# A change to a kernel

A Trainium2 kernel in raw Bass. Each change is traced through the code before it is run; then its result is given, and at the end why.

## The inputs

From the reference program:

~~~python
kernel_name = 'mk_perceiver_d1_seqx_r2_ac9f15'
~~~

The reference program's inputs, by name, type and shape:

~~~text
x: float32 [1, 256, 2048]
ctx_4096: float32 [1, 25088, 2048]
L0_attn_Wq: float32 [2048, 64, 32]
L0_attn_bq: float32 [64, 32]
L0_attn_Wk: float32 [2048, 64, 8]
L0_attn_bk: float32 [64, 8]
L0_attn_Wv: float32 [2048, 64, 8]
L0_attn_bv: float32 [64, 8]
L0_ffn_W_base: float32 [2048, 2048]
L0_ffn_b_base: float32 [2048]
L0_ffn_W_gate: float32 [8, 2048]
L0_ffn_A: float32 [8, 16, 2048]
L0_ffn_B: float32 [8, 2048, 16]
~~~

## The kernel

This version passes the check below. Parts that the changes do not touch are left out, as marked.

~~~python
from contextlib import ExitStack
import concourse.bass as bass
from concourse import mybir
F32 = mybir.dt.float32
U32 = mybir.dt.uint32
ALU = mybir.AluOpType
ACT = mybir.ActivationFunctionType
AX = mybir.AxisListType
F32R = mybir.dt.float32r
BF16 = mybir.dt.bfloat16
P = 128
BANK = 512
LN_EPS = 1e-5
LOWEST = -3.0e38
RING = 2
X_RING = 4
X0_BANKS = (0, 1, 6, 7)
PLAIN_BANK = 2
SCORE_BANK = 2
MID_BANK = 4
OUT_BANK = 6
def perceiver_block(nc, x, ctx, wq, bq, wk, bk, wv, bv, w_base, b_base, w_gate, lora_a, lora_b, out):
    _, TOK, DIM = x.shape
    KEYS = ctx.shape[1]
    DH, HEADS = bq.shape
    KVH = bk.shape[1]
    REP = HEADS // KVH
    EXPERTS, RANK, _ = lora_a.shape
    OUTF = w_base.shape[0]
    TT = TOK // P
    DC = DIM // P
    KB = 512
    KT = KB // P
    NB = KEYS // KB
    PIECES = 4
    QKC = DH * KVH
    ER = EXPERTS * RANK
    AG = ER + EXPERTS
    SCALE = 1.0 / float(DH) ** 0.5
    FB = OUTF // KB
    OCT = P // 8
    SQ = 32
    QR = P // SQ
    QF = DIM // QR
    RG = KB // SQ
    HALF = QF // 2
    CH = DC // 2
    RING_CH = 4
    RING_TR = 4
    LEAD = 3
    AHEAD = 3
    assert TT == 2 and QKC == BANK and ER == P and NB * KB == KEYS and NB % 2 == 1 and DIM == PIECES * BANK
    X_GROUPS = TT * DC // 4
    G_X0 = 0
    G_PT = G_X0 + X_GROUPS
    G_X1 = G_PT + TT * NB
    G_A = G_X1 + X_GROUPS
    G_GATE = G_A + DC // 4
    G_SUM = G_GATE + 1
    G_GSUM = G_SUM + 1
    G_OC = G_GSUM + 1
    X_START = (G_X0, G_X1)
    H_V = 0
    B_STEP = 8
    H_B = H_V + 2 * TT + B_STEP
    def h_att(o):
        return H_V + 2 * TT + o + (DC // 4 if o >= B_STEP else 0)
    PC = QKC // P
    BASE_W = FB * DC
    ALL_W = BASE_W + FB * PC
    PRE_W = DC
    STEP_W = 3
    MORE_W = BASE_W + RING_CH
    assert OCT * STEP_W == BASE_W - PRE_W
    def by_pool(w):
        return w < BASE_W and w % 4 == 3
    def users_before(w):
        return w + 1 - (RING_CH if w < MORE_W else 2 * RING_CH)
    def dve_splits(w):
        return DC * NB + sum(not by_pool(k) for k in range(w + 1))
    def pool_splits(w):
        return sum(by_pool(k) for k in range(w + 1))
    with ExitStack() as stack:
        def sem(name):
            return stack.enter_context(nc.semaphore(name))
        cursor = [(nc.sbuf_base + 63) // 64 * 64]
        def room(size):
            at = cursor[0]
            cursor[0] += (size + 31) // 32 * 32
            assert cursor[0] <= nc.sbuf_usable_end
            return at
        def put(at, name, shape, dt=F32):
            return nc.alloc_sbuf_tensor_at(name, shape, dt, offset=at)
        def sb(name, shape, dt=F32):
            size = 4
            for n in shape[1:]:
                size *= n
            return put(room(size), name, shape, dt)
        KIB = 1024
# ... lines 100 to 186 left out
        def late(name, shape, dt=F32):
            size = 4
            for n in shape[1:]:
                size *= n
            at = late_at[0]
            late_at[0] += (size + 31) // 32 * 32
            assert late_at[0] <= late_end
            return put(at, name, shape, dt)
# ... lines 195 to 223 left out
        ps = stack.enter_context(nc.psum_tensor("ps", [P, 8, BANK], F32))
        qk_dram = nc.dram_tensor("qk_dram", (2, 3, KVH, TOK, DH), BF16)
        wq_dram = nc.dram_tensor("wq_dram", (DIM, QKC), F32)
        wt_dram = nc.dram_tensor("wt_dram", (DC, P, OUTF), F32)
        wp_dram = nc.dram_tensor("wp_dram", (PC, P, OUTF), F32)
# ... lines 229 to 239 left out
        group_done = sem("group_done")
        hi_drained = sem("hi_drained")
# ... lines 242 to 244 left out
        nat_hi_ready = sem("nat_hi_ready")
        nat_ready = [sem(f"nat_ready{j}") for j in range(PIECES)]
        chunk_transposed = sem("chunk_transposed")
        chunk_hi = sem("chunk_hi")
        chunk_split = sem("chunk_split")
        chunk_used = sem("chunk_used")
        dve_step = sem("dve_step")
        var_ready = sem("var_ready")
        std_ready = sem("std_ready")
        xhat_ready = sem("xhat_ready")
        scores_ready = sem("scores_ready")
        blkmax_ready = sem("blkmax_ready")
        max_ready = sem("max_ready")
        probs_ready = sem("probs_ready")
        alpha_ready = sem("alpha_ready")
        denom_scaled = sem("denom_scaled")
        denom_ready = sem("denom_ready")
        out_ready = sem("out_ready")
        acc_updated = sem("acc_updated")
        x_again = sem("x_again")
        win_loaded = sem("win_loaded")
        win_turned = sem("win_turned")
        win_half = sem("win_half")
        win_summed = sem("win_summed")
        wt_stored = [sem(f"wt_stored{k}") for k in range(5)]
        w_rows_loaded = [sem(f"w_rows_loaded{j}") for j in range(PIECES)]
        base_loaded = [sem(f"base_loaded{j}") for j in range(RING_TR)]
        pool_split = sem("pool_split")
        w_used = sem("w_used")
        qkv_done = sem("qkv_done")
        qk_part1 = sem("qk_part1")
        qk_rested = sem("qk_rested")
        qk_part2 = sem("qk_part2")
        qk_split = sem("qk_split")
        v_copied = [sem(f"v_copied{t}") for t in range(TT)]
        v_zeroed = sem("v_zeroed")
        qk_stored = sem("qk_stored")
        qk_back = sem("qk_back")
        a_loaded = sem("a_loaded")
        b_loaded = sem("b_loaded")
        gate_loaded = sem("gate_loaded")
        att_scores = sem("att_scores")
        att_maxed = sem("att_maxed")
        att_shifted = sem("att_shifted")
        att_exped = sem("att_exped")
        att_out = sem("att_out")
        att_recip = sem("att_recip")
        att_normed = sem("att_normed")
        att_back = sem("att_back")
        a_summed = sem("a_summed")
        base_first = sem("base_first")
        base_kept = [sem(f"base_kept{t}") for t in range(TT)]
        o_kept = sem("o_kept")
        oc_ready = sem("oc_ready")
        router_kept = sem("router_kept")
        x1b_ready = sem("x1b_ready")
        x1_summed = sem("x1_summed")
        router_done = sem("router_done")
        gate_max = sem("gate_max")
        gate_exped = sem("gate_exped")
        hw_ready = sem("hw_ready")
        hwt_done = sem("hwt_done")
        hwt_ready = sem("hwt_ready")
        base_done = sem("base_done")
        y_ready = sem("y_ready")
        stored = sem("stored")
        x_dram = x[0].rearrange("(t p) d -> p t d", p=P)
        out_dram = out[0].rearrange("(t p) d -> p t d", p=P)
        wk_rows = wk.rearrange("(a c i) d h -> a i c (d h)", a=QR, i=SQ)
        wv_rows = wv.rearrange("(a c i) d h -> a i c (d h)", a=QR, i=SQ)
        wq_rows = wq_dram.rearrange("(a c i) n -> a i c n", a=QR, i=SQ)
        def w_hi(w):
            return (more_hi if w >= MORE_W and w // RING_CH % 2 else ch_hi)[:, w % RING_CH, :]
        def w_lo(w):
            return (more_lo if w >= MORE_W and w // RING_CH % 2 else ch_lo)[:, w % RING_CH, :]
        class Turn:
            def __init__(self, i, step, off=0):
                self.i, self.step, self.off, self.parity = i, step, off, (1 + step) % 2
                self.first = isinstance(i, int) and i < 0
                self.last = isinstance(i, int) and 2 * i + 1 + step == NB - 1
                self.over = isinstance(i, int) and 2 * i + 1 + step == NB
                self.second = isinstance(i, int) and 2 * i + 1 + step == 1
            def times(self, n, plus=0):
                if isinstance(self.i, int):
                    return n * (2 * self.i + 1 + self.step) + plus
                return self.i * (2 * n) + n * (2 * self.off + 1 + self.step) + plus
        def x0_part(part, k):
            return part[:, k // TT * 4:k // TT * 4 + 4, k % TT * P:(k % TT + 1) * P]
        def piece_of(v, by_tiles):
            return (v % PIECES, v // PIECES) if by_tiles else (v // TT, v % TT)
        def out_bank(v, by_tiles):
            return SCORE_BANK + v - PIECES if by_tiles and v >= PIECES else OUT_BANK + v % 2
        FIRST = Turn(-1, 1)
        START = (Turn(0, 0), Turn(0, 1))
        PAIRS = (NB - 3) // 2
        WQ_PAIRS = DC // 2
        LAST_M = PAIRS - WQ_PAIRS
        assert LAST_M == OUTF // P - 1
        REST = (Turn(PAIRS, 0), Turn(PAIRS, 1))
        PIECE_AFTER = {5: 0, 7: 1, 9: 2, 11: 3, 13: 4, 15: 5}
        LATE_AFTER = {1: 6, 3: 7}
        def in_pairs(eng, work):
            with eng.Fori(1, WQ_PAIRS) as i:
                for step in range(2):
                    work(Turn(i, step))
        def in_w_pairs(eng, work):
            with eng.Fori(0, PAIRS - WQ_PAIRS) as m:
                for step in range(2):
                    work(Turn(m, step, WQ_PAIRS), m)
        block = stack.enter_context(nc.Block())
        @block.sync
        def _(sp):
            def load_rows(j, src):
                sp.dma_start(raw[:, j % 2], src).then_inc(raw_loaded[j], 16)
            def ctx_rows(row0, j):
                return ctx[0, bass.ds(row0, KB), j * BANK:(j + 1) * BANK].rearrange("(t p) d -> p t d", p=P)
            def load_quarters(h, src, to=quart, done=quart_loaded):
                for a in range(QR):
                    sp.dma_start(to[a * SQ:(a + 1) * SQ, h], src(a)).then_inc(done[h], 16)
            def ctx_quarter(row0, h):
                return lambda a: ctx[0, bass.ds(row0, KB), a * QF + h * HALF:a * QF + (h + 1) * HALF].rearrange(
                    "(r j) x -> j r x", j=SQ)
            def load_in_chunks(to, src, a, done):
                sp.dma_start(to.rearrange("p (c a i) -> p a c i", a=QR, i=SQ)[:, a],
                             src[:, a * QF:(a + 1) * QF].rearrange("p (c i) -> p c i", i=SQ)).then_inc(done, 16)
            def load_win(m):
                for a in range(QR):
                    sp.dma_start(win[a * SQ:(a + 1) * SQ],
                                 w_base[bass.ds(m * P, P), a * QF:(a + 1) * QF].rearrange("(r j) x -> j r x", j=SQ)
                                 ).then_inc(win_loaded, 16)
            def store_turned(m, k):
                sp.wait_ge(win_turned, m * 5 + k + 1)
                if k < 4:
                    to, of = wt_dram[4 * k:4 * k + 4, :, bass.ds(m * P, P)], stages[k % 2]
                else:
                    to, of = wp_dram[:, :, bass.ds(m * P, P)], stage2
                sp.dma_start(to.rearrange("c p o -> p c o"), of[:].rearrange("p (c o) -> p c o", c=4)).then_inc(wt_stored[k], 16)
            for t in range(TT):
                for half in range(2):
                    cols = slice(half * DIM // 2, (half + 1) * DIM // 2)
                    sp.dma_start(x_in[:, t, cols], x_dram[:, t, cols]).then_inc(x_loaded[t][half], 16)
            for h in range(2):
                load_quarters(h, ctx_quarter(0, h), quart0, quart0_loaded)
            load_quarters(0, ctx_quarter(KB, 0))
            for j in range(2):
                load_rows(j, ctx_rows(0, j))
            load_quarters(1, ctx_quarter(KB, 1))
            for j in range(2):
                sp.wait_ge(nat_ready[j], 1)
                load_rows(j + 2, ctx_rows(0, j + 2))
            def next_quarters(turn, h, src):
                sp.wait_ge(chunk_transposed, turn.times(DC, CH * (h + 1)))
                load_quarters(h, src)
            def next_block(turn, m=None):
                step = turn.step if m is not None else None
                quarter = ctx_quarter
                next_quarters(turn, 0, quarter(turn.times(KB, KB), 0))
                if step == 1:
                    store_turned(m, 3)
                for j in range(2):
                    sp.wait_ge(nat_ready[j + 2], turn.times(1))
                    load_rows(j, ctx_rows(turn.times(KB), j))
                if step == 0:
                    store_turned(m, 0)
                next_quarters(turn, 1, quarter(turn.times(KB, KB), 1))
                if step == 0:
                    store_turned(m, 1)
                for j in range(2):
                    sp.wait_ge(nat_ready[j], turn.times(1, 1))
                    load_rows(j + 2, ctx_rows(turn.times(KB), j + 2))
                    if j == 0 and step == 1:
                        store_turned(m, 4)
                if step == 0:
                    store_turned(m, 2)
                if step == 1:
                    for k in (3, 4):
                        sp.wait_ge(wt_stored[k], m * 16 + 16)
                    load_win(m + 1)
            for turn in START:
                next_block(turn)
            in_pairs(sp, next_block)
            sp.wait_ge(wq_stored, 16 * DC)
            load_win(0)
            in_w_pairs(sp, next_block)
            def load_expert(e):
                sp.dma_start(b_nat[:, :, e * RANK:(e + 1) * RANK],
                             lora_b[e].rearrange("(o p) r -> p o r", p=P)).then_inc(b_loaded, 16)
            next_block(REST[0], LAST_M)
            for e in range(EXPERTS // 2):
                load_expert(e)
            def load_w_rows(j, src):
                for a in range(QR):
                    sp.dma_start(w_rows[j][a * SQ:(a + 1) * SQ], src[a][:, 4 * j:4 * j + 4, :]).then_inc(w_rows_loaded[j], 16)
            last_row0 = REST[1].times(KB)
            sp.wait_ge(chunk_transposed, DC * (NB - 1) + CH)
            store_turned(LAST_M, 3)
            for j in range(2):
                sp.wait_ge(nat_ready[j + 2], NB - 1)
                load_rows(j, ctx_rows(last_row0, j))
            sp.dma_start(x_nat[:], x_dram).then_inc(x_again, 16)
            for e in range(EXPERTS // 2, EXPERTS):
# ... lines 446 to 470 left out
            def store_qk(n, w, of):
                for t in range(TT):
                    sp.wait_ge(qk_split, TT * n + t + 1)
                    sp.dma_start(qk_dram[w, :, :, t * P:(t + 1) * P].rearrange("s g m d -> m (s g) d"),
                                 of[:, t].rearrange("p s (g d) -> p (s g) d", d=DH)).then_inc(qk_stored, 16)
            def heads_back(w, to, parts):
                sp.wait_ge(qk_stored, TT * (2 - w) * 16)
                for k, part in enumerate(parts):
                    for t in range(TT):
                        at = P // TT * t + KVH * k
                        sp.dma_start(to[at:at + KVH], qk_dram[w, part, :, t * P:(t + 1) * P]).then_inc(qk_back, 16)
# ... lines 482 to 499 left out
        def _(pool):
# ... lines 501 to 512 left out
            def lo_piece(j, ready):
                pool.wait_ge(nat_hi_ready, ready)
                for t in range(KT):
                    last = pool.tensor_tensor(nat_lo[:, j, t], raw[:, j % 2, t], nat_hi[:, j, t].bitcast(F32), ALU.subtract)
                last.then_inc(nat_ready[j], 1)
            def split_block(turn, pieces=range(PIECES)):
                for j in pieces:
                    lo_piece(j, turn.times(PIECES, j + 1))
# ... lines 521 to 538 left out
            def sum_win(m):
                pool.wait_ge(win_turned, m * 5 + 4)
                pool.tensor_tensor(win4[:, :, 0], win4[:, :, 0], win4[:, :, 1], ALU.add).then_inc(win_half, 1)
                pool.tensor_tensor(win4[:, :, 2], win4[:, :, 2], win4[:, :, 3], ALU.add).then_inc(win_half, 1)
                pool.wait_ge(win_half, m * 2 + 2)
                pool.wait_ge(wt_stored[2], m * 16 + 16)
                pool.tensor_tensor(stage[:], win4[:, :, 0], win4[:, :, 2], ALU.add).then_inc(win_summed, 1)
            def w_pair(turn, m):
                if turn.step == 1:
                    sum_win(m)
                split_block(turn)
# ... lines 550 to 566 left out
                else:
                    pool.wait_ge(chunk_split, dve_splits(w - RING_TR))
                pool.dma_start(tr[:, w % RING_TR, :], of).then_inc(base_loaded[w % RING_TR], 16)
            def lo_base(w):
                pool.wait_ge(chunk_hi, DC * NB + w + 1)
                pool.tensor_tensor(w_lo(w), tr[:, w % RING_TR, :], w_hi(w).bitcast(F32),
                                   ALU.subtract).then_inc(pool_split, 1)
            for w in range(RING_TR):
                load_base(w)
            pool.wait_ge(xhat_ready, 2 * TT)
            pool.wait_ge(lo_drained, G_A)
            def sums(src, out, rows, before):
                quads = src[rows].rearrange("p (n j) -> p n j", j=REP)
                first, second = half_sum[0][rows], half_sum[1][rows]
                pool.tensor_tensor(first, quads[:, :, 0], quads[:, :, 1], ALU.add).then_inc(a_summed, 1)
                pool.tensor_tensor(second, quads[:, :, 2], quads[:, :, 3], ALU.add).then_inc(a_summed, 1)
                pool.wait_ge(a_summed, before + 2)
                for c in range(PC):
                    cols = slice(c * P, (c + 1) * P)
                    to = out[rows, cols].rearrange("p (a b g) -> p b a g", a=QR, b=PC)
                    pool.tensor_tensor(to, first[:, cols].rearrange("p (b a g) -> p b a g", a=QR, b=PC),
                                       second[:, cols].rearrange("p (b a g) -> p b a g", a=QR, b=PC),
                                       ALU.add).then_inc(a_summed, 1)
                pool.wait_ge(a_summed, before + 2 + PC)
            pool.wait_ge(gate_loaded, 16 * QR)
            sums(side_rows, gate_sum, slice(64, 64 + EXPERTS), 0)
            pool.wait_ge(a_loaded, 16 * QR)
            sums(a_nat, a_sum, slice(0, P), 2 + PC)
            lo_base(3)
            for w in range(RING_TR, 2 * RING_TR):
                load_base(w)
            pool.wait_ge(qkv_done, 3 * TT)
            pool.memset(v_t[:, :, :, :], 0.0).then_inc(v_zeroed, 1)
            pool.wait_ge(v_zeroed, 1)
            for j in range(2):
                pool.memset(v_t[DH * j:DH * (j + 1), :, :, (KVH + 1) * j + KVH], 1.0).then_inc(v_zeroed, 1)
            pool.wait_ge(v_zeroed, 3)
            def add_bias(piece):
                t, cols = piece // FB, slice(piece % FB * KB, (piece % FB + 1) * KB)
                if piece == 0:
                    pool.wait_ge(bias_loaded, 4 * 16)
                    pool.wait_ge(group_done, G_GSUM + 1)
                pool.tensor_tensor(x2_b[:, t, cols], acc[:, t, cols], b_base_all[:, cols], ALU.add).then_inc(x1b_ready, 1)
            for w in range(2 * RING_TR, ALL_W):
                load_base(w)
                if by_pool(w - 3):
                    lo_base(w - 3)
                if w in BIAS_AFTER:
                    add_bias(BIAS_AFTER[w])
        @block.scalar
        def _(act):
            def bank4(bank):
                return ps[:, bank, :].rearrange("p (a m) -> p a m", a=4)
            def hi_group(g, bank, dst, src):
                act.wait_ge(group_done, g + 1)
                act.copy(dst, src).then_inc(hi_drained, 1)
            def plain_group(h, dst):
                act.wait_ge(plain_done, h + 1)
                act.copy(dst, bank4(PLAIN_BANK + h % 2)).then_inc(plain_drained, 1)
            def hi_x_tile(g0, tile):
                for k in range(tile * X_GROUPS // TT, (tile + 1) * X_GROUPS // TT):
                    hi_group(g0 + k, k % X_RING, xt_hi[:, (k % 4) * 4:(k % 4) * 4 + 4, (k // 4) * P:(k // 4 + 1) * P],
                             bank4(k % X_RING))
            def hi_chunk(number, c):
                act.wait_ge(chunk_transposed, number + 1)
                if not isinstance(number, int) or number >= RING_CH:
                    act.wait_ge(chunk_used, number + 1 - RING_CH)
                act.copy(ch_hi[:, c % RING_CH, :], tr[:, c % RING_TR, :]).then_inc(chunk_hi, 1)
            def deviation(n, t):
                act.wait_ge(var_ready, TT * n + t + 1)
                act.activation(std[:, t:t + 1], (var3 if n == 2 else var_eps)[:, t:t + 1], ACT.Sqrt).then_inc(std_ready, 1)
            def hi_piece(j, loads, free, users):
                act.wait_ge(raw_loaded[j], loads)
                if users is not None:
                    act.wait_ge(users, free)
                act.copy(nat_hi[:, j], raw[:, j % 2]).then_inc(nat_hi_ready, 1)
            def softmax(turn, q):
                new, old = 1 - turn.parity, turn.parity
                act.wait_ge(max_ready, turn.times(TT, q + 1))
                act.activation(probs[:, q, :], ps[:, SCORE_BANK + TT * new + q, :], ACT.Exp,
                               bias=neg_max[:, new, q:q + 1],
                               accum_out=row_sum[:, q:q + 1]).then_inc(probs_ready, 1)
                act.activation(alpha[:, new, q:q + 1], neg_max[:, old, q:q + 1], ACT.Exp,
                               bias=neg_max[:, new, q:q + 1], scale=-1.0).then_inc(alpha_ready, 1)
            def probs_group(turn, q):
                hi_group(turn.times(TT, G_PT + q - TT), q, pt_hi[:, q], bank4(q))
            def row_piece(turn, j):
                hi_piece(j, turn.times(16, 16), turn.times(8, 2 * j + 2 - 8), None if turn.first else out_ready)
            def late_row_piece(turn, j):
                hi_piece(j, turn.times(16), turn.times(8, 2 * j + 2 - 16), None if turn.second else out_ready)
            FIRST_ROWS = {16: 0, 18: 1}
            SECOND_ROWS = {15: 0, 18: 1}
            ROWS = {11: 0, 15: 1}
            def iteration(turn):
                late = {} if turn.first else {8: 2, 11: 3} if turn.second else {LEAD: 2, 7: 3}
                for c in range(LEAD, DC if turn.last else DC + LEAD):
                    hi_chunk(turn.times(DC, c), c)
                    if c == LEAD and not turn.first:
                        for q in range(TT):
                            softmax(turn, q)
                    if c in (6, 7) and not turn.first:
                        probs_group(turn, c - 6)
                    if c in late:
                        late_row_piece(turn, late[c])
                    rows = FIRST_ROWS if turn.first else SECOND_ROWS if turn.second else ROWS
                    if c in rows:
                        row_piece(turn, rows[c])
            for t in range(TT):
                deviation(0, t)
            act.wait_ge(consts_set, 3)
            act.activation(early_exp[:, 0:1], ones[:, 0:1], ACT.Exp)
            for k in range(X_GROUPS):
                hi_group(G_X0 + k, X0_BANKS[k % X_RING], x0_part(xt_hi, k), bank4(X0_BANKS[k % X_RING]))
            for c in range(LEAD):
                hi_chunk(c, c)
            iteration(FIRST)
            for turn in START:
                iteration(turn)
            in_pairs(act, iteration)
            in_w_pairs(act, lambda turn, m: iteration(turn))
            for turn in REST:
                iteration(turn)
            end = Turn(NB // 2, 0)
            for q in range(TT):
                softmax(end, q)
            late_row_piece(end, 2)
            for q in range(TT):
                probs_group(end, q)
            late_row_piece(end, 3)
            def w_piece(n, j, users, free):
                act.wait_ge(w_rows_loaded[j], 64 * (n + 1))
                act.wait_ge(users, free)
                act.copy(nat_hi[:, j], w_rows[j][:]).then_inc(nat_hi_ready, 1)
            def wk_piece(j):
                w_piece(0, j, out_ready, 8 * (NB - 1) + PIECES + j + 1)
            def next_w_piece(n, j):
                if j < PIECES - 1:
                    w_piece(n, j, w_used, (PIECES - 1) * (n - 1) + j + 1)
                else:
                    w_piece(n, j, qkv_done, TT * n)
            deviation(1, 0)
            wk_piece(0)
            wk_piece(1)
            hi_x_tile(G_X1, 0)
            wk_piece(2)
            wk_piece(3)
            deviation(1, 1)
            hi_x_tile(G_X1, 1)
            def first_parts(n, to):
                for t in range(TT):
                    act.wait_ge(qkv_done, n * TT + t + 1)
                    act.copy(to[:, t, 0].rearrange("p (g d) -> p g d", g=KVH),
                             ps[:, QKV_BANKS[n] + t, :].rearrange("p (d g) -> p g d", g=KVH)).then_inc(qk_part1, 1)
            def second_parts(n, to):
                for t in range(TT):
                    act.wait_ge(qk_rested, n * TT + t + 1)
                    act.copy(to[:, t, 1], qk_rest[:, t]).then_inc(qk_part2, 1)
            def hi_base(w):
                act.wait_ge(base_loaded[w % RING_TR], 16 * (w // RING_TR + 1))
                act.wait_ge(chunk_used, DC * NB + users_before(w))
                if w == MORE_W:
                    act.wait_ge(x1b_ready, TT * FB)
                    act.wait_ge(x1_summed, TT)
                act.copy(w_hi(w), tr[:, w % RING_TR, :]).then_inc(chunk_hi, 1)
            def keep_base(ob):
                act.wait_ge(base_first, ob + 1)
                if ob == 0:
                    act.wait_ge(qk_stored, 4 * 16)
                    act.wait_ge(group_done, G_GSUM + 1)
                act.activation(base_x[:, 0, ob * KB:(ob + 1) * KB], ps[:, 0, :], ACT.Copy,
                               scale=ln_b[:, 0:1]).then_inc(base_kept[0], 1)
            for j in range(PIECES - 1):
                next_w_piece(1, j)
            first_parts(0, k_nat)
            next_w_piece(1, PIECES - 1)
            second_parts(0, k_nat)
            for w in range(RING_CH):
                hi_base(w)
            for j in range(PIECES - 1):
                next_w_piece(2, j)
            next_w_piece(2, PIECES - 1)
            first_parts(1, q_nat)
            second_parts(1, q_nat)
            act.wait_ge(qkv_done, 3 * TT)
            src = ps[:, QKV_BANKS[2], :].rearrange("p (d g) -> p g d", g=KVH)
            act.copy(v_dup[:, 0, :, 0, :], src).then_inc(v_copied[0], 1)
            act.copy(v_dup[:, 0, :, 1, :], src).then_inc(v_copied[0], 1)
            def v_group(k):
                t, half = k // 2, k % 2
                act.wait_ge(plain_done, H_V + k + 1)
                for j in range(2):
                    rows, col = slice(DH * j, DH * (j + 1)), (KVH + 1) * j + 4 * half
                    tokens = bank4(PLAIN_BANK + k % 2)[rows].rearrange("p g (m j) -> p g m j", j=2)[:, :, :, j]
                    last = act.copy(v_t[rows, t, :, col:col + 4].rearrange("p m g -> p g m"), tokens)
                    if j == 1:
                        last.then_inc(plain_drained, 1)
            def exponent(o):
                act.wait_ge(att_shifted, o + 1)
                act.activation(att_e[:, o % 2, :], att_e[:, o % 2, :], ACT.Exp, scale=SCALE).then_inc(att_exped, 1)
            for w in range(RING_CH, PRE_W + RING_CH):
                hi_base(w)
                k = w - RING_CH
# ... lines 769 to 786 left out
            def b_group(k):
                plain_group(H_B + k, b_t[:, 4 * k * P:(4 * k + 4) * P].rearrange("p (a m) -> p a m", a=4))
            def hi_then_keep(w):
                hi_base(w)
                if (w - RING_CH) % DC == DC - 1:
                    keep_base((w - RING_CH) // DC)
# ... lines 793 to 836 left out
        def _(dve):
            chain = [0]
            end = Turn(NB // 2, 0)
            def link(ins):
                chain[0] += 1
                ins.then_inc(dve_step, 1)
                dve.wait_ge(dve_step, chain[0])
            def bank4(bank):
                return ps[:, bank, :].rearrange("p (a m) -> p a m", a=4)
            def lo_group(g, dst, src, hi):
                dve.wait_ge(hi_drained, g + 1)
                dve.tensor_tensor(dst, src, hi.bitcast(F32), ALU.subtract).then_inc(lo_drained, 1)
            def lo_x_tile(g0, tile):
                for k in range(tile * X_GROUPS // TT, (tile + 1) * X_GROUPS // TT):
                    c, t = slice((k % 4) * 4, (k % 4) * 4 + 4), slice((k // 4) * P, (k // 4 + 1) * P)
                    lo_group(g0 + k, xt_lo[:, c, t], bank4(k % X_RING), xt_hi[:, c, t])
            def variance(t):
                link(dve.bn_aggr(mean_var[:, t, :], stats[:, t].rearrange("p a b -> p (a b)")))
                dve.tensor_scalar(var_eps[:, t:t + 1], mean_var[:, t, 1:2], LN_EPS, None, ALU.add).then_inc(var_ready, 1)
            def factors(n, tiles, last, inverse, other, of=var_eps):
                dve.wait_ge(std_ready, TT * n + last + 1)
                link(dve.reciprocal(inverse[:, tiles], std[:, tiles]))
                link(dve.tensor_tensor(other[:, tiles], of[:, tiles], inverse[:, tiles], ALU.mult))
                link(dve.tensor_tensor(inverse[:, tiles], other[:, tiles], std[:, tiles], ALU.add))
                link(dve.tensor_scalar(other[:, tiles], inverse[:, tiles], 0.5, None, ALU.mult))
                link(dve.reciprocal(inverse[:, tiles], other[:, tiles]))
            def normalise(t, src, dst):
                to = dst[:, t, :].rearrange("p (c a i) -> p a c i", a=QR, i=SQ)
                from_ = src[:, t, :].rearrange("p (a c i) -> p a c i", a=QR, i=SQ)
                dve.tensor_scalar(to, from_, mean_var[:, t, 0:1], ln_a[:, t:t + 1],
                                  ALU.subtract, ALU.mult).then_inc(xhat_ready, 1)
# ... lines 868 to 877 left out
            def lo_x0(k):
                lo_group(G_X0 + k, x0_part(xt_lo, k), bank4(X0_BANKS[k % X_RING]), x0_part(xt_hi, k))
            for k in range(X_GROUPS - LEAD):
                lo_x0(k)
            def transpose_chunk(number, c, blocks):
                if not isinstance(number, int) or number >= RING_TR:
                    dve.wait_ge(chunk_split, number + 1 - RING_TR)
                zeroth = isinstance(number, int) and number < DC
                if c % CH == 0:
                    if zeroth:
                        dve.wait_ge(quart0_loaded[c // CH % 2], 16 * QR)
                    else:
                        dve.wait_ge(quart_loaded[c // CH % 2], blocks)
                src = (quart0 if zeroth else quart)[:, c // CH % 2].rearrange("p r (c i) -> p c r i", i=SQ)[:, c % CH]
                dve.transpose(tr[:, c % RING_TR, :].rearrange("p (r i) -> p r i", i=SQ), src).then_inc(chunk_transposed, 1)
            def lo_chunk(number, c):
                dve.wait_ge(chunk_hi, number + 1)
                dve.tensor_tensor(ch_lo[:, c % RING_CH, :], tr[:, c % RING_TR, :], ch_hi[:, c % RING_CH, :].bitcast(F32),
                                  ALU.subtract).then_inc(chunk_split, 1)
# ... lines 897 to 914 left out
            def rescale(turn):
                dve.wait_ge(acc_updated, turn.times(8, 2 - 8))
                dve.wait_ge(denom_ready, turn.times(1))
                dve.wait_ge(alpha_ready, turn.times(TT))
                dve.tensor_tensor(denom_s[:, :], denom[:, :], alpha[:, 1 - turn.parity, :], ALU.mult).then_inc(denom_scaled, 1)
                dve.wait_ge(denom_scaled, turn.times(1))
                dve.tensor_tensor(denom[:, :], denom_s[:, :], row_sum[:, :], ALU.add).then_inc(denom_ready, 1)
            def add_pieces(turn, vs):
                for v in vs:
                    dc, q = piece_of(v, turn.over)
                    piece = acc[:, q, dc * BANK:(dc + 1) * BANK]
                    dve.wait_ge(out_ready, turn.times(8, v + 1 - 8))
                    dve.scalar_tensor_tensor(piece, piece, alpha[:, 1 - turn.parity, q:q + 1],
                                             ps[:, out_bank(v, turn.over), :],
                                             ALU.mult, ALU.add).then_inc(acc_updated, 1)
            def add_late_piece(turn, v):
                dc, q = piece_of(v, False)
                piece = acc[:, q, dc * BANK:(dc + 1) * BANK]
                dve.wait_ge(out_ready, turn.times(8, v + 1 - 16))
                dve.scalar_tensor_tensor(piece, piece, alpha[:, turn.parity, q:q + 1], ps[:, out_bank(v, False), :],
                                         ALU.mult, ALU.add).then_inc(acc_updated, 1)
            def probs_group(turn, q):
                lo_group(turn.times(TT, G_PT + q - TT), pt_lo[:, q], bank4(q), pt_hi[:, q])
            ADD_AFTER = {9: 0, 11: 1, 13: 2, 15: 3, 17: 4}
            ADD_LATE_AFTER = {3: 5, 5: 6, 7: 7}
# ... lines 940 to 952 left out
            def iteration(turn, m=None):
                lagging = not turn.first and not turn.second
                if not turn.first:
                    for q in range(TT):
                        maximum(turn, q)
                for c in range(LEAD, DC if turn.last else DC + LEAD):
                    lo_chunk(turn.times(DC, c), c)
                    n = c + AHEAD
                    if n < DC or not turn.last:
                        transpose_chunk(turn.times(DC, n), n, turn.times(16 * QR, 16 * QR * (n // DC)))
                    if c == 6 and not turn.first:
                        probs_group(turn, 0)
                    if c in ADD_LATE_AFTER and lagging:
                        add_late_piece(turn, ADD_LATE_AFTER[c])
                    if c == 7 and not turn.first:
                        probs_group(turn, 1)
                        rescale(turn)
                    if c in ADD_AFTER and not turn.first:
                        add_pieces(turn, (ADD_AFTER[c],))
                    if m is not None and (turn.step, c) in TURN_AFTER:
                        turn_win(m, TURN_AFTER[turn.step, c])
            iteration(FIRST)
# ... lines 975 to 985 left out
            for q in range(TT):
                probs_group(end, q)
            rescale(end)
            dve.wait_ge(denom_ready, NB + 1)
            link(dve.reciprocal(denom_s[:, :], denom[:, :]))
            dve.wait_ge(x_again, 16)
            def finish_piece(v):
                dc, q = piece_of(v, True)
                cols = slice(dc * BANK, (dc + 1) * BANK)
                add_pieces(end, (v,))
                dve.wait_ge(acc_updated, 8 * (NB - 1) + 2 + v + 1)
                link(dve.scalar_tensor_tensor(acc[:, q, cols], acc[:, q, cols], denom_s[:, q:q + 1], x_nat[:, q, cols],
                                              ALU.mult, ALU.add))
                last = dve.bn_stats(stats[:, q, dc, :], acc[:, q, cols])
                if dc == PIECES - 1:
                    link(last)
# ... lines 1002 to 1012 left out
            def lo_w_piece(n, j):
                dve.wait_ge(nat_hi_ready, (NB + n) * PIECES + j + 1)
                dve.tensor_tensor(nat_lo[:, j], w_rows[j][:], nat_hi[:, j].bitcast(F32), ALU.subtract).then_inc(nat_ready[j], 1)
# ... lines 1016 to 1019 left out
            def rests(n, of):
                for t in range(TT):
                    dve.wait_ge(qk_part1, TT * n + t + 1)
                    if n > 0:
                        dve.wait_ge(qk_split, TT * (n - 1) + t + 1)
                    dve.tensor_tensor(qk_rest[:, t].rearrange("p (g d) -> p g d", g=KVH),
                                      ps[:, QKV_BANKS[n] + t, :].rearrange("p (d g) -> p g d", g=KVH),
                                      of[:, t, 0].rearrange("p (g d) -> p g d", g=KVH),
                                      ALU.subtract).then_inc(qk_rested, 1)
            def third_parts(n, of):
                for t in range(TT):
                    dve.wait_ge(qk_part2, TT * n + t + 1)
                    dve.tensor_tensor(of[:, t, 2], qk_rest[:, t], of[:, t, 1], ALU.subtract).then_inc(qk_split, 1)
            def lo_base(w):
                dve.wait_ge(chunk_hi, DC * NB + w + 1)
                dve.tensor_tensor(w_lo(w), tr[:, w % RING_TR, :], w_hi(w).bitcast(F32),
                                  ALU.subtract).then_inc(chunk_split, 1)
            def keep_base(ob):
                dve.wait_ge(chunk_used, DC * (NB + ob + 1))
                if ob == 0:
                    dve.wait_ge(qk_stored, 4 * 16)
                    dve.wait_ge(group_done, G_GSUM + 1)
                dve.tensor_scalar(base_x[:, 1, ob * KB:(ob + 1) * KB], ps[:, 1, :], ln_b[:, 1:2], None,
                                  ALU.mult).then_inc(base_kept[1], 1)
# ... lines 1044 to 1048 left out
            for w in range(RING_CH):
                if not by_pool(w):
                    lo_base(w)
            for j in range(PIECES):
# ... lines 1053 to 1059 left out
            def shifted(o):
                dve.wait_ge(att_scores, o + 1)
                sc = ps[:, MID_BANK + o % 2, :].rearrange("p (m e) -> p m e", e=DH)
                dve.tensor_reduce(att_max[:, o % 2, :], sc, AX.X, ALU.max).then_inc(att_maxed, 1)
                dve.wait_ge(att_maxed, o + 1)
                if o >= 2:
                    dve.wait_ge(plain_done, h_att(o - 2) + 1)
                dve.tensor_tensor(att_e[:, o % 2, :].rearrange("p (m e) -> p m e", e=DH), sc,
                                  att_max[:, o % 2, :].unsqueeze(2).broadcast_to([P, 8, DH]),
                                  ALU.subtract).then_inc(att_shifted, 1)
            for w in range(RING_CH, PRE_W + RING_CH):
                if not by_pool(w):
                    lo_base(w)
                k = w - RING_CH
# ... lines 1074 to 1101 left out
            for o in range(OCT):
# ... lines 1103 to 1105 left out
                for k in range(STEP_W):
                    if not by_pool(w + k):
                        lo_base(w + k)
                    if (w - RING_CH + k) % DC == DC - 1:
# ... lines 1110 to 1129 left out
            def lo_oc(t):
                lo_group(G_OC + t, oc_lo[:, :, t * P:(t + 1) * P], bank4(PLAIN_BANK + t), oc_hi[:, :, t * P:(t + 1) * P])
# ... lines 1132 to 1145 left out
            def lo_sum(k):
                lo_base(BASE_W + k)
            def x2_tile(t):
                dst = x2_b[:, t, :].rearrange("p (n j) -> p n j", j=REP)
                dve.wait_ge(x1b_ready, TT * FB)
                link(dve.tensor_tensor(dst, dst, o_nat[:, t, :].unsqueeze(2).broadcast_to([P, QKC, REP]), ALU.add))
# ... lines 1152 to 1190 left out
            lo_sum(11)
            x2_tile(0)
            lo_sum(12)
            x2_tile(1)
            lo_sum(13)
            def with_base(ob):
                for t in range(TT):
                    piece = slice(ob * KB, (ob + 1) * KB)
                    link(dve.scalar_tensor_tensor(x2_b[:, t, piece], base_x[:, t, piece], ln3_a[:, t:t + 1], x2_b[:, t, piece],
                                                  ALU.mult, ALU.add))
            def result(ob):
                for t in range(TT):
                    piece = slice(ob * KB, (ob + 1) * KB)
                    dve.wait_ge(base_done, TT * ob + t + 1)
                    dve.scalar_tensor_tensor(x2_b[:, t, piece], ps[:, SUM_BANKS[ob] + t, :], ln3_a[:, t:t + 1], x2_b[:, t, piece],
                                             ALU.mult, ALU.add).then_inc(y_ready, 1)
            with_base(0)
            lo_sum(14)
            with_base(1)
            lo_sum(15)
            result(0)
            with_base(2)
            result(1)
            with_base(3)
            result(2)
            result(3)
        @block.tensor
        def _(pe):
            def product(bank, a_hi, a_lo, b_hi, b_lo, start, stop=False):
                out_ = ps[:, bank, 0:b_hi.shape[-1]]
                pe.matmul(out_, a_hi, b_hi, start=start, stop=False)
                pe.matmul(out_, a_hi, b_lo, start=False, stop=False)
                return pe.matmul(out_, a_lo, b_hi, start=False, stop=stop)
            def group(g, bank, ins, back=RING):
                if not isinstance(g, int) or g >= back:
                    pe.wait_ge(lo_drained, g + 1 - back)
                for a, src in enumerate(ins):
                    last = pe.transpose(ps[:, bank, a * P:(a + 1) * P], src, ident[:, :])
                last.then_inc(group_done, 1)
            def x_groups(n, g0, src, tiles=range(TT)):
                for k in [k for k in range(X_GROUPS) if k // 4 in tiles]:
                    if k % 4 == 0:
                        pe.wait_ge(xhat_ready, TT * n + k // 4 + 1)
                    if k == 2 and n == 1:
                        pe.wait_ge(acc_updated, 8 * (NB - 1) + 2 + PIECES + 2)
                    group(g0 + k, k % X_RING, back=k + 1 if k < X_RING else X_RING, ins=
                          [src[:, k // 4, ((k % 4) * 4 + a) * P:((k % 4) * 4 + a + 1) * P] for a in range(4)])
            def x_part(part, c, t):
                return part[:, c, t * P:(t + 1) * P]
            def plain_group(h, ins):
                if h >= 2:
                    pe.wait_ge(plain_drained, h - 1)
                for a, src in enumerate(ins):
                    last = pe.transpose(ps[:, PLAIN_BANK + h % 2, a * P:(a + 1) * P], src, ident[:, :])
                last.then_inc(plain_done, 1)
            pe.wait_ge(consts, 1)
            for k in range(X_GROUPS):
                if k < TT:
                    pe.wait_ge(xhat_ready, k + 1)
                group(G_X0 + k, X0_BANKS[k % X_RING],
                      [x_hat0[:, k % TT, (k // TT * 4 + a) * P:(k // TT * 4 + a + 1) * P] for a in range(4)],
                      back=X_RING)
            def chunk_scores(turn, c):
                if turn.first and c % 4 == 0:
                    pe.wait_ge(lo_drained, G_X0 + TT * (c // 4 + 1))
                pe.wait_ge(chunk_split, turn.times(DC, c + 1))
                for q in range(TT):
                    last = product(SCORE_BANK + TT * turn.parity + q, x_part(xt_hi, c, q), x_part(xt_lo, c, q),
                                   ch_hi[:, c % RING_CH, :], ch_lo[:, c % RING_CH, :], start=(c == 0), stop=(c == DC - 1))
                    if q == 0 and c == DC - 1:
                        last.then_inc(scores_ready, 1)
                last.then_inc(chunk_used, 1)
            def probs_group(turn, q):
                pe.wait_ge(probs_ready, turn.times(TT, q + 1 - TT))
                group(turn.times(TT, G_PT + q - TT), q, [probs[:, q, a * P:(a + 1) * P] for a in range(4)])
            def weighted_piece(turn, v):
                if v == 0:
                    pe.wait_ge(lo_drained, turn.times(TT, G_PT))
                dc, q = piece_of(v, turn.over)
                pe.wait_ge(nat_ready[dc], turn.times(1))
                if not (turn.over and v >= PIECES):
                    pe.wait_ge(acc_updated, turn.times(8, v + 1 - 8))
                for t in range(KT):
                    last = product(out_bank(v, turn.over), pt_hi[:, q, t, :], pt_lo[:, q, t, :],
                                   nat_hi[:, dc, t, :], nat_lo[:, dc, t, :], start=(t == 0), stop=(t == KT - 1))
                last.then_inc(out_ready, 1)
            def late_piece(turn, v):
                dc, q = piece_of(v, False)
                pe.wait_ge(nat_ready[dc], turn.times(1, -1))
                pe.wait_ge(acc_updated, turn.times(8, v + 1 - 16))
                for t in range(KT):
                    last = product(out_bank(v, False), pt_hi[:, q, t, :], pt_lo[:, q, t, :],
                                   nat_hi[:, dc, t, :], nat_lo[:, dc, t, :], start=(t == 0), stop=(t == KT - 1))
                last.then_inc(out_ready, 1)
            def iteration(turn):
                lagging = not turn.first and not turn.second
                for c in range(DC):
                    chunk_scores(turn, c)
                    if c in LATE_AFTER and lagging:
                        late_piece(turn, LATE_AFTER[c])
                    if c in (2, 3) and not turn.first:
                        probs_group(turn, c - 2)
                    if c in PIECE_AFTER and not turn.first:
                        weighted_piece(turn, PIECE_AFTER[c])
            iteration(FIRST)
            for turn in START:
                iteration(turn)
            in_pairs(pe, iteration)
            in_w_pairs(pe, lambda turn, m: iteration(turn))
            for turn in REST:
                iteration(turn)
            end = Turn(NB // 2, 0)
            for v in (6, 7):
                late_piece(end, v)
            for q in range(TT):
                probs_group(end, q)
            for v in range(TT * PIECES - 1):
                weighted_piece(end, v)
            x_groups(1, G_X1, x_nat, tiles=(0,))
            weighted_piece(end, TT * PIECES - 1)
            bias = (side_rows[0:1, 0:QKC], side_rows[32:32 + REP, 0:QKC], side_rows[0:1, QKC:2 * QKC])
            bias_ones = (ones[0:1, :], ones[32:32 + REP, :], ones[0:1, :])
            def projection(n, c, t):
                last = product(QKV_BANKS[n] + t, x_part(xt_hi, c, t), x_part(xt_lo, c, t),
                               nat_hi[:, c // 4, c % 4, :], nat_lo[:, c // 4, c % 4, :],
                               start=False, stop=(c == DC - 1))
                if c == DC - 1:
                    last.then_inc(qkv_done, 1)
                elif c % 4 == 3 and t == TT - 1:
                    last.then_inc(w_used, 1)
            def projection_bias(n, t):
                pe.matmul(ps[:, QKV_BANKS[n] + t, :], bias_ones[n], bias[n], start=True, stop=False)
            pe.wait_ge(bias_loaded, 3 * 16)
            pe.wait_ge(acc_updated, 8 * (NB - 1) + 2 + PIECES)
            for t in range(TT):
                projection_bias(0, t)
                pe.wait_ge(lo_drained, G_X1 + X_GROUPS // TT * (t + 1))
                for c in range(DC):
                    if c % 4 == 0:
                        pe.wait_ge(nat_ready[c // 4], NB + 1)
                    projection(0, c, t)
                    if t == 0 and c == 11:
                        x_groups(1, G_X1, x_nat, tiles=(1,))
            for n in (1, 2):
                if n == 1:
                    pe.wait_ge(acc_updated, 8 * NB + 2)
                if n == 2:
                    pe.wait_ge(qk_rested, TT)
                for t in range(TT):
                    projection_bias(n, t)
                for c in range(DC):
                    if c % 4 == 0:
                        pe.wait_ge(nat_ready[c // 4], NB + n + 1)
                    for t in range(TT):
                        projection(n, c, t)
            def split_done(w):
                if by_pool(w):
                    pe.wait_ge(pool_split, pool_splits(w))
                else:
                    pe.wait_ge(chunk_split, dve_splits(w))
            def base_chunk(w):
                ob, c = w // DC, w % DC
                split_done(w)
                for t in range(TT):
                    if c == 0 and ob:
                        pe.wait_ge(base_kept[t], ob)
                    last = product(t, x_part(xt_hi, c, t), x_part(xt_lo, c, t),
                                   w_hi(w), w_lo(w), start=(c == 0), stop=(c == DC - 1))
                    if c == DC - 1 and t == 0:
                        last.then_inc(base_first, 1)
                last.then_inc(chunk_used, 1)
            def pair_scores(o):
                for t in range(TT):
                    for m in range(8 * o, 8 * o + 8):
                        at = slice(P // TT * t, P // TT * t + KVH * len(Q_PARTS))
                        last = pe.matmul(ps[64 * t:64 * t + DH, MID_BANK + o % 2, (m % 8) * DH:(m % 8 + 1) * DH],
                                         q_t[at, m, :], k_t[at, m, :],
                                         start=True, stop=True)
                last.then_inc(att_scores, 1)
            def chunk_cols(src, c):
                return src[:, c * P:(c + 1) * P]
            def gate_group(g, src, count):
                pe.wait_ge(lo_drained, g - 1)
                for c in range(count):
                    last = pe.transpose(ps[:, MID_BANK + g % 2, c * EXPERTS:(c + 1) * EXPERTS],
                                        chunk_cols(src[64:64 + EXPERTS], c),
                                        ident[64:64 + EXPERTS, 64:64 + EXPERTS])
                last.then_inc(group_done, 1)
            for w in range(PRE_W):
                base_chunk(w)
                if w in A_AFTER:
                    if 0 in A_AFTER[w]:
                        pe.wait_ge(a_loaded, 16 * QR)
                        pe.wait_ge(qk_rested, 2 * TT)
                    for g in A_AFTER[w]:
                        group(G_A + g, MID_BANK + (G_A + g) % 2, [chunk_cols(a_nat, 4 * g + a) for a in range(4)])
                if w == GATE_AFTER:
                    pe.wait_ge(gate_loaded, 16 * QR)
                    gate_group(G_GATE, side_rows, DC)
                if w == SUM_AFTER:
                    pe.wait_ge(a_summed, 2 * (2 + PC))
                    group(G_SUM, MID_BANK + G_SUM % 2, [chunk_cols(a_sum, a) for a in range(PC)])
# ... lines 1393 to 1406 left out
            def rows_out(oo):
# ... lines 1408 to 1416 left out
                last.then_inc(att_out, 1)
            def router_chunks(first, end_):
                for c in range(first, end_):
                    for t in range(TT):
                        if c == 0:
                            pe.wait_ge(base_kept[t], FB)
                        last = product(t, x_part(xt_hi, c, t), x_part(xt_lo, c, t), ag_hi[:, c, :], ag_lo[:, c, :],
                                       start=(c == 0), stop=(c == DC - 1))
                    if c == DC - 1:
                        last.then_inc(router_done, 1)
# ... lines 1427 to 1468 left out
            def sum_chunks(ob):
                for c in range(PC):
                    w = BASE_W + PC * ob + c
                    split_done(w)
                    for t in range(TT):
                        last = product(SUM_BANKS[ob] + t, x_part(oc_hi, c, t), x_part(oc_lo, c, t),
                                       w_hi(w), w_lo(w), start=(c == 0))
                    last.then_inc(chunk_used, 1)
            def experts_out(ob):
                for t in range(TT):
                    pe.matmul(ps[:, SUM_BANKS[ob] + t, :], hw_t[:, t, :], b_t[:, ob * KB:(ob + 1) * KB],
                              start=False, stop=True).then_inc(base_done, 1)
# ... lines 1481 to 1494 left out
Q_PARTS = (0, 0, 1, 1, 0, 2)
K_PARTS = (0, 1, 0, 1, 2, 0)
QKV_BANKS = (6, 4, 6)
SUM_BANKS = (6, 2, 0, 4)
A_AFTER = {1: (0, 1), 3: (2, 3)}
GATE_AFTER = 5
SUM_AFTER = 6
GSUM_AFTER = 7
V_AFTER = {9: (0, 1), 11: (2, 3)}
TURN_AFTER = {(0, 8): 0, (0, 12): 1, (0, 16): 2, (1, 4): 3, (1, 14): 4}
BIAS_AFTER = {22 + 4 * i: i for i in range(8)}
SUM_AT = (10, 11)
EXP_AT = 2
_INS = ["x", "ctx_4096", "L0_attn_Wq", "L0_attn_bq", "L0_attn_Wk", "L0_attn_bk", "L0_attn_Wv", "L0_attn_bv",
        "L0_ffn_W_base", "L0_ffn_b_base", "L0_ffn_W_gate", "L0_ffn_A", "L0_ffn_B"]
def kernel(**inputs):
# ... lines 1511 to 1515 left out
    for name in _INS:
        a = np.ascontiguousarray(inputs[name])
        arrays[f"in_{name}_dram"] = a
        args.append(nc.dram_tensor(f"in_{name}_dram", a.shape, mybir.dt.from_np(a.dtype), kind="ExternalInput").ap())
    out = nc.dram_tensor("out_dram", inputs["x"].shape, F32, kind="ExternalOutput").ap()
# ... lines 1521 to 1524 left out
~~~

## The check

Each version is built for the chip and then run in the instruction-level simulator with its race detector on. The run must end, and the outputs must be finite and agree with the reference within bounds. A version can fail by a data race, a semaphore race, a deadlock, NaN or inf, wrong values, a read of memory that it has not written, or a refusal by the build. The simulator fills memory that was never written with NaN and refuses most reads of bytes that still belong to an earlier tile.

## Change 1, to the kernel above

~~~diff
--- before.py
+++ after.py
@@ -1288,8 +1288,9 @@
                     chunk_scores(turn, c)
                     if c in LATE_AFTER and lagging:
                         late_piece(turn, LATE_AFTER[c])
-                    if c in (2, 3) and not turn.first:
-                        probs_group(turn, c - 2)
+                    if c == 2 and not turn.first:
+                        for q in range(TT):
+                            probs_group(turn, q)
                     if c in PIECE_AFTER and not turn.first:
                         weighted_piece(turn, PIECE_AFTER[c])
             iteration(FIRST)
~~~

### Trace

1. The diff has one hunk, in the tensor queue's `iteration`. `if c in (2, 3)` with `probs_group(turn, c - 2)` becomes `if c == 2` with a loop over q = 0, 1. The q = 1 group moves from after chunk 3 and late piece 7 to directly after the q = 0 group. It touches PSUM bank 1 (`group(..., q, ...)`), `probs[:, 1]`, waits on `probs_ready` and `lo_drained`, and the increment of `group_done`. Consumers downstream of that increment write `pt_hi[:, 1]` and `pt_lo[:, 1]`.

2. Sizes: DIM = 4 × 512 = 2048, DC = 16, TT = 2, X_GROUPS = 8, G_PT = 8. `times(n)` gives 0 for FIRST, n for START[0] (the `second` turn) and 2n for START[1], the first `lagging` turn.
   PE order per lagging turn, before: chunk 1, late 6, chunk 2, group q0, chunk 3, late 7, group q1, chunk 4.
   After: chunk 1, late 6, chunk 2, group q0, group q1, chunk 3, late 7, chunk 4.

3. Can the earlier q1 group hang? In turn 2 it waits `probs_ready` ≥ 4 + 2 - 2 = 4. ACT performs both softmaxes at c == LEAD = 3, after `hi_chunk(35, 3)`, whose `chunk_used` wait is 35 + 1 - 4 = 32: only earlier turns' chunks. Neither chunk 3 of this turn nor late 7 is needed for that wait. `maximum` is left out, so its waits are not visible; its calls for q = 0 and 1 stand together at the head of the DVE turn. The printed lines show no cycle.

4. Is bank 1 free? Here g = 4 + 8 + 1 - 2 = 11, and `group` waits `lo_drained` ≥ 11 + 1 - 2 = 10, meaning groups 0 to 9 are subtracted, turn 1's q1 group (g = 9) among them. Its ACT copy precedes that through `hi_drained`. Bank 1 closes at this wait. Group numbering on `group_done` is unchanged: 10, then 11.

5. What does late 7 read? `piece_of(7, False)` is (3, 1), so `late_piece` reads `pt_hi[:, 1, t, :]` and `pt_lo[:, 1, t, :]`, the transposed probabilities of the previous turn. Does the moved group allow those to be overwritten first?

6. DVE side, `pt_lo[:, 1]`: at c = 7 the order is `add_late_piece(turn, 7)`, then `probs_group(turn, 1)`. The former waits `out_ready` ≥ 16 + 8 - 16 = 8. Turn 1 gives 6 increments (pieces 0 to 5), late 6 the seventh, late 7 the eighth. The subtract into `pt_lo[:, 1]` stands behind that wait on the same queue, so this half closes.

7. ACT side, `pt_hi[:, 1]`: `probs_group(turn, 1)` runs at c = 7 and issues `act.wait_ge(group_done, 12)`, then `act.copy(pt_hi[:, 1], ...)`. Formerly the twelfth group came after late 7 on PE; the Trainium skill states that matmuls start and complete in program order, so `group_done` 12 implied late 7 was finished. Now `group_done` 12 precedes chunk 3 and late 7.

8. Does another ACT wait cover late 7? `hi_chunk(39, 7)` waits `chunk_used` ≥ 36: 32 plus chunks 0 to 3. Chunk 3's increment is on its last score matmul, before late 7. `chunk_transposed` ≥ 40 comes from DVE at c = 4, before its c = 7 wait for piece 7; the DVE wait at c = 5 is for piece 6 only. `late_row_piece(turn, 3)` at c = 7 waits `out_ready` ≥ 8, but stands after `probs_group(turn, c - 6)` in the ACT body. At c = 3, `late_row_piece(turn, 2)` waits 16 + 6 - 16 = 6. No printed wait orders the copy after late 7.

9. Overlap is also plausible in time. Chunk 3 releases `hi_chunk` 7, and PE goes straight into late 7's 4 × 3 matmuls, eight of which read `pt_hi[:, 1]`. After one chunk copy ACT may write all of `pt_hi[:, 1]`, replacing old probabilities with new ones while PE reads them. The same occurs in every later lagging turn.

10. Other places. START[0] has no late pieces; its pieces 0 to 5 start after c = 5 and wait `lo_drained`, so they close. Late 6 reads `pt_hi[:, 0]` and still precedes group q0. The tail issues late 6 and 7 before both groups and is untouched.

11. The fault is a write after read on `pt_hi[:, 1]`, ACT against PE, first in START[1]. Wrong values could follow, but the missing order itself holds on every schedule, so the race detector should report it first.

Verdict before the run: it fails with a data race (chance of passing: 3 in 100).

### Result

The version failed with a data race.

~~~text
RaceCondition: Single-core race (core 0)
WRITE(pt_hi_58) without proper synchronization with prior op READ(pt_hi_58) which is PE instruction #350, but this WRITE is only synchronized with PE instructions through #348.
Prior Instruction I-4813 :  PE Matmult out=[dt.float32@ps_set+3584:[[4096, 128], [1, 512]]] in=[dt.float32r@nat_lo_53_set+6144:[[8192, 128], [1, 512]], dt.float32r@pt_hi_58_set+512:[[1024, 128], [1, 128]]] start_tensor_calc=False stop_tensor_calc=False tile_size=(128, 128) tile_position=(0, 0) 
Current Instruction I-1473 : ACT TensorCopy wait:S[group_done]>=12 out=[dt.float32r@pt_hi_58_set+512:[[1024, 128], [1, 512]]] in=[dt.float32@ps_set+512:[[4096, 128], [1, 512]]]  update:S[hi_drained]++1
~~~

## Trying a fix

Steps 7 and 8 found this fault. The ACT copy `I-1473` writes `pt_hi[:, 1]` after `group_done` >= 12, which covers PE only through #348; #350 is late 7's `nat_lo` product. The copy needs its own `out_ready` wait, leaving the moved group early.

~~~diff
--- before.py
+++ after.py
@@ -665,4 +665,6 @@
                         for q in range(TT):
                             softmax(turn, q)
+                    if c == 7 and not turn.first and not turn.second:
+                        act.wait_ge(out_ready, turn.times(8, -8))
                     if c in (6, 7) and not turn.first:
                         probs_group(turn, c - 6)
~~~

In START[1] the wait is `out_ready` >= 8, reached by late 7's last matmul, so the copy follows every read of the old `pt_hi[:, 1]`. Piece 0 cannot add its count before the copy, because it waits for `lo_drained`. Late 7 needs chunk 3 and the addition of piece 5, neither behind ACT's c = 7, and `late_row_piece(turn, 3)` already waits for this count. The left-out `maximum` leaves a small risk of another fault. Chance of passing: 93 in 100.

The patched version passed the check.

The run confirms that the early q = 1 group and the added wait pass without a race or a hang; the patched version was not run on a chip. The patch cures the fault and keeps the moved group. As in the original kernel, ACT's q = 1 copy starts only after late 7, whose old reads it must follow. The try credited the wrong wait with #348. In START[1] `group_done` >= 12 covers PE's matmuls and transposes only through the q = 1 group, #342; the cover through #348, chunk 3's last matmul, comes from the `chunk_used` >= 36 wait in `hi_chunk(39, 7)`. Neither wait reaches late 7, so the patch is unaffected. Placing `late_row_piece(turn, 3)` ahead of that copy would give the same `out_ready` order, but adds its `raw_loaded` wait; no run tested that.

## Why change 1 failed

Of its own engine's reads, an increment covers only those that the engine finished before it. In the original order group q1 followed late 7 on the tensor queue. The PSUM page of the Trainium skill has matmuls complete in program order, so the group's increment covered the old reads as well.

A chip would be exposed too: the architecture page of the Trainium skill calls unsynchronised concurrent access a real hazard.

The trace in hindsight. Steps 7 and 8 decided it and hold: the first found the order that was lost, the second that no other ACT wait supplied it.

Step 3 rested partly on the left-out `maximum`. The failing run stopped at the race and said nothing of later turns. The patched version ran to its end with the q = 1 group still early, so that position causes no hang in the simulator. No second fault showed.

To carry over. When work that carries an increment is moved earlier on its queue, check every access that used to precede the increment: an engine that waits on it may have relied on it to cover those accesses too. Here the PSUM bank stayed guarded, and the buffer that ACT overwrites did not.
